# A change to a kernel

A Trainium2 kernel in raw Bass. Each change is traced through the code before it is run; then its result is given, and at the end why.

## The inputs

From the reference program:

~~~python
kernel_name = 'mk_xattn_seq_d1_seqx_r4_cb2d96'
~~~

The reference program's inputs, by name, type and shape:

~~~text
x: float32 [16, 512, 256]
ctx_1024: float32 [16, 1601, 256]
L0_xattn_Wq: float32 [256, 256]
L0_xattn_bq: float32 [256]
L0_xattn_Wk: float32 [256, 256]
L0_xattn_bk: float32 [256]
L0_xattn_Wv: float32 [256, 256]
L0_xattn_bv: float32 [256]
L0_xattn_Wo: float32 [256, 256]
L0_xattn_bo: float32 [256]
L0_xattn_W1: float32 [256, 1024]
L0_xattn_b1: float32 [1024]
L0_xattn_W2: float32 [1024, 256]
L0_xattn_b2: float32 [256]
L0_xattn_ln_q_g: float32 [256]
L0_xattn_ln_q_b: float32 [256]
L0_xattn_ln_ff_g: float32 [256]
L0_xattn_ln_ff_b: float32 [256]
~~~

## The kernel

This version passes the check below. Parts that the changes do not touch are left out, as marked.

~~~python
from contextlib import ExitStack
import concourse.bass as bass
from concourse import mybir
F32 = mybir.dt.float32
F32R = mybir.dt.float32r
I32 = mybir.dt.int32
ACT = mybir.ActivationFunctionType
ALU = mybir.AluOpType
AX = mybir.AxisListType
P = 128
B, LQ, D = 16, 512, 256
LK = 1601
H, DH = 16, 16
FF = 1024
EPS = 1e-5
KC = D // P
FM = FF // P
KT = (LK + P - 1) // P
LAST = LK - (KT - 1) * P
CHUNK = 512
NCH = (LK + CHUNK - 1) // CHUNK
QT = LQ // P
HH = H // 2
UNITS = KT * 2
PARTS = 2
K_ROWS = (0, 0, 1)
Q_ROWS = (0, 1, 0)
STACK = 16 * len(K_ROWS)
ROWS = STACK + PARTS
HALF = 64
PAIRS = HH // 2
VH = DH + 1
VW = VH * (HH - 1) + 32
QH = LQ // 2
PLACED = 2 * 4 * len(K_ROWS)
N_LOADS = 5 + 7 + 2 + 8
def keys_in(t):
    return P if t < KT - 1 else LAST
def width(c):
    return min(CHUNK, LK - c * CHUNK)
def tiles_in(c):
    return range(4 * c, min(4 * c + 4, KT))
PREPARE = (
    [(0, 1, "v", 0), (2, 3, "v", 1), (4, 5, "v", 2), (11, 11, "v", 3)],
    [(u, u, "ctx", (n // KC, n % KC)) for n, u in enumerate((0, 1, 2, 3, 5, 6, 7, 8))]
    + [(12, 13, "k", 0), (14, 15, "k", 1), (16, 17, "k", 2), (18, 18, "k", 3), (19, 19, "x", 0), (20, 20, "x", 1),
       (24, 24, "q", 0)],
# ... lines 48 to 50 left out
PREPARED = ((0, 1), (1, 0), (1, 0), (1, 1))
FINISH = (
    [(7, 9, "wo", 0), (18, 18, "h", 0), (20, 21, "wo", 1), (24, 24, "w1", (0, 0))],
    [(10, 10, "w1", (0, 1))],
    [(8, 8, "w1", (0, 2)), (10, 10, "w1", (0, 3)), (13, 15, "w2", 0), (17, 17, "h", 1), (18, 19, "w1", (1, 0)),
     (20, 21, "w1", (1, 1))],
    [(11, 12, "w1", (1, 2)), (14, 15, "w1", (1, 3)), (18, 20, "w2", 1)],
)
TURN = [(22, 22, "turn", 0)]
def in_order(*lists):
    return sorted(sum(lists, []), key=lambda step: step[:2])
FIRST = tuple(in_order(p, TURN) for p in PREPARE)
BOTH = tuple(in_order(p, f, TURN) for p, f in zip(PREPARE, FINISH))
LAST_BATCH = (BOTH[0],) + tuple(in_order(f, TURN) for f in FINISH[1:3]) + (FINISH[3],)
PER_BATCH = sum(map(len, BOTH))
BEFORE = sum(len(PREPARE[q]) for q in (1, 2, 3)) + 1
LATER = BEFORE + sum(map(len, FIRST)) - PER_BATCH
EPILOGUE = FINISH[0] + FINISH[1] + FINISH[2] + FINISH[3]
def starts(first, quarters):
    return [first + sum(map(len, quarters[:q])) for q in range(4)]
def at(steps, u):
    return [(n, kind, arg) for n, (_, last, kind, arg) in enumerate(steps) if last == u]
def index(steps, kind, arg):
    return [step[2:] for step in steps].index((kind, arg))
def products(kind, arg):
    if kind in ("v", "ctx"):
        c = arg if kind == "v" else arg[0]
        return [(t, kc) for t in tiles_in(c) for kc in (range(KC) if kind == "v" else [arg[1]])]
    first, second = {"turn": (1, 1), "x": (QT, 1), "k": (1, KC), "q": (1, KC), "wo": (2, 4), "h": (KC, 2), "w1": (2, KC), "w2": (2, FM)}[kind]
    return [(i, j) for i in range(first) for j in range(second)]
def products_at(steps, u):
    found = []
    for n, (first, last, kind, arg) in enumerate(steps):
        todo, units = products(kind, arg), last - first + 1
        for k, product in enumerate(todo):
            if first + k * units // len(todo) == u:
                found.append((n, kind, arg, product, k, k == len(todo) - 1))
    return found
M_ROWS = QT * 4
TAIL = width(NCH - 1) + 1
M_STEPS = [step for p in range(2) for step in
           [(e, p, t, c) for t in range(QT) for c in range(NCH - 1) for e in range(2)] + [(e, p, None, None) for e in range(2)]]
PER_TILE = len(M_STEPS) // KT
assert PER_TILE * KT == len(M_STEPS) and len(M_STEPS) % 2 == 0
M_END = 20
OWN = M_END // 2 * PER_TILE
EARLY = len(M_STEPS) - OWN
MAX_PHASE = 0.5
FIRST_MAXIMA = 26
STAGES = 3
X_UNIT = 4
def maxima(b, q, slot):
    ahead, m = (1, EARLY + slot) if slot < OWN else (2, slot - OWN)
    if isinstance(b, int) and b == B - 1 and q + ahead >= 4:
        return None
    return b + (q + ahead) // 4, (q + ahead) % 4, m
PARTNER = (1, 0, 1, 0)
def plan(steps):
    units = []
    for t in range(KT):
        for n, u in enumerate((2 * t, 2 * t + 1)):
            unit = []
            for k in (2 * n, 2 * n + 1):
                unit += [("scores", PARTNER[k]), ("max", PER_TILE * t + k)]
            units.append(unit + [("pv", None)] * n + [("side", product) for product in products_at(steps, u)])
    return units
def wait(eng, sem, value):
    if not (isinstance(value, int) and value <= 0):
        eng.wait_ge(sem, value)
class Tally:
    def __init__(self, sem):
        self.sem, self.start, self.here, self.loop = sem, 0, 0, None
    def inc(self, ins):
        self.here += 1
        ins.then_inc(self.sem, 1)
    @property
    def value(self):
        if self.loop is None:
            return self.start + self.here
        i, per = self.loop
        return i * per + (self.start - per + self.here)
    def enter(self, i, per):
        self.start, self.here, self.loop = self.start + self.here, 0, (i, per)
    def leave(self, rounds):
        assert self.here == self.loop[1], f"a round counts {self.here}"
        self.start, self.here, self.loop = self.start + self.here * rounds, 0, None
DVE_SEQ_PER_BATCH = 54
POOL_SEQ_PER_BATCH = 56
def xattn_kernel(nc, x, ctx, wq, bq, wk, bk, wv, bv, wo, bo, w1, b1, w2, b2, gq, cq, gf, cf, out):
    with ExitStack() as stack:
        def sb(name, shape, dt=F32):
            return stack.enter_context(nc.sbuf_tensor(name, shape, dt))
        def sem(name):
            return stack.enter_context(nc.semaphore(name))
        ident = sb("ident", [P, P])
        wq_sb = sb("wq_sb", [P, KC, D])
        wk_sb = sb("wk_sb", [P, KC, D])
        wv_sb = sb("wv_sb", [P, KC, D])
        wo_pad = sb("wo_pad", [P, 4, D])
        w1_sb = sb("w1_sb", [P, KC, FF])
        w2_sb = sb("w2_sb", [P, FM, D])
        bq_c = sb("bq_c", [P, KC])
        bk_c = sb("bk_c", [P, KC])
        bv_pad = sb("bv_pad", [P, 4])
        b1_c = sb("b1_c", [P, FM])
        half_b1 = sb("half_b1", [P, FM])
        gq_c, cq_c, gf_c, cf_c = (sb(n, [P, KC]) for n in ("gq_c", "cq_c", "gf_c", "cf_c"))
        bo_row = sb("bo_row", [P, D])
        b2_row = sb("b2_row", [P, D])
        ctx_nat = sb("ctx_nat", [P, 2, 4, D])
        ctxT = sb("ctxT", [P, KC, LK])
        x_nat = sb("x_nat", [P, QT, D])
        qnT = sb("qnT", [P, KC, LQ])
        whole = sb("whole", [P, 2, CHUNK])
        k_parts = sb("k_parts", [P, PARTS, LK], F32R)
        q_parts = sb("q_parts", [P, PARTS, LQ], F32R)
        k_stack = [sb(f"k_stack{s}", [P, PAIRS, LK], F32R) for s in range(2)]
        q_stack = [sb(f"q_stack{s}", [P, PAIRS, LQ], F32R) for s in range(2)]
        v_sb = [sb(f"v_sb{s}", [P, KT, VW]) for s in range(2)]
        chunk_max = sb("chunk_max", [P, M_ROWS, NCH])
        neg_max = sb("neg_max", [P, M_ROWS])
        neg_parts = sb("neg_parts", [P, PARTS, M_ROWS], F32R)
# ... lines 173 to 175 left out
        denom = sb("denom", [P, LQ])
        inverse = sb("inverse", [P, LQ // 32])
        attT = sb("attT", [P, 4, LQ])
        stats = sb("stats", [P, QT, 6])
        moments = sb("moments", [P, QT, 2])
        rstd, half_var, newton = (sb(n, [P, QT]) for n in ("rstd", "half_var", "newton"))
        resid = [sb(f"resid{i}", [P, 2, D]) for i in range(2)]
        h_nat = sb("h_nat", [P, 2, D])
        hT = sb("hT", [P, KC, QH])
        tanh_sb = sb("tanh_sb", [P, 2 * QH])
        ffT = sb("ffT", [P, FM, QH])
        scores = stack.enter_context(nc.psum_tensor("scores", [P, 4 * LQ], F32))
        o_ps = stack.enter_context(nc.psum_tensor("o_ps", [P, LQ], F32))
        side = stack.enter_context(nc.psum_tensor("side", [P, CHUNK], F32))
        rows_ps = stack.enter_context(nc.psum_tensor("rows_ps", [P, 2, CHUNK], F32))
        loaded = sem("loaded")
        zeroed = sem("zeroed")
        ident_made = sem("ident_made")
        bv_spread = sem("bv_spread")
        bo_product = sem("bo_product")
        bo_made = sem("bo_made")
        setup_done = sem("setup_done")
        ones_set = sem("ones_set")
        ctx_landed = [sem(f"ctx_landed{i}") for i in range(2)]
        x_landed = sem("x_landed")
        x_guessed = sem("x_guessed")
        h_guessed = sem("h_guessed")
        xn_ready = sem("xn_ready")
        side_ready = sem("side_ready")
        side_read = sem("side_read")
        split = sem("split")
        pool_seq = sem("pool_seq")
        placed = [sem(f"placed{g}") for g in range(4)]
        scores_ready = sem("scores_ready")
        exp_done = sem("exp_done")
        pv_done = sem("pv_done")
        o_copied = sem("o_copied")
        inverted = sem("inverted")
        att_ready = sem("att_ready")
        rows_ready = sem("rows_ready")
        rows_read = sem("rows_read")
        max_negated = sem("max_negated")
        shift_landed = sem("shift_landed")
        resid_landed = [sem(f"resid_landed{i}") for i in range(2)]
        resid_ready = sem("resid_ready")
        h_ready = sem("h_ready")
        mlp_biased = sem("mlp_biased")
        silu_done = sem("silu_done")
        y_stored = [sem(f"y_stored{i}") for i in range(2)]
        dve_seq = sem("dve_seq")
        passed = sem("passed")
        def wait_apart(eng, sem, value):
            wait(eng, sem, value)
            if not isinstance(value, int):
                eng.sem_inc(passed, 1)
        def step_value(start, k):
            b, c = start
            return b * PER_BATCH + (c + k + 1)
        def per_quarter(n, b, q, more):
            return b * (4 * n) + (n * q + more)
        def walk(eng, prologue, quarter, epilogue, tallies=()):
            prologue()
            for q, c in enumerate(starts(BEFORE, FIRST)):
                quarter(0, q, (0, c), FIRST[q])
            for b in range(1, B - 1):
                for q, c in enumerate(starts(LATER, BOTH)):
                    quarter(b, q, (b, c), BOTH[q])
            for q, c in enumerate(starts(LATER, LAST_BATCH)):
                quarter(B - 1, q, (B - 1, c), LAST_BATCH[q])
            epilogue((B - 1, LATER + sum(map(len, LAST_BATCH))))
        block = stack.enter_context(nc.Block())
        @block.sync
        def _(sp):
            def column(dst, src, n):
                with nc.allow_non_contiguous_dma(reason="a bias, once"):
                    sp.dma_start(dst[:, 0:n], src.rearrange("(c p) -> p c", p=P)).then_inc(loaded, 16)
            def load_ctx(b, c):
                if c < NCH - 1:
                    src = ctx[b, CHUNK * c:CHUNK * (c + 1), :].rearrange("(t p) d -> p t d", p=P)
                    sp.dma_start(ctx_nat[:, c % 2, :, :], src).then_inc(ctx_landed[c % 2], 16)
                else:
                    sp.dma_start(ctx_nat[0:LAST, c % 2, 0, :], ctx[b, CHUNK * c:LK, :]).then_inc(ctx_landed[c % 2], 16)
            def load_x(b):
                sp.dma_start(x_nat[:, :, :], x[b].rearrange("(t p) d -> p t d", p=P)).then_inc(x_landed, 16)
            def load_resid(b, hf):
                wait_apart(sp, y_stored[hf], b * 16)
                sp.dma_start(resid[hf][:, :, :], x[b, QH * hf:QH * (hf + 1), :].rearrange("(t p) d -> p t d", p=P))\
                    .then_inc(resid_landed[hf], 16)
            def place(dst, src, rows, g):
                for slot, part in enumerate(rows):
                    for h in range(4 * (g % 2), 4 * (g % 2) + 4):
                        first = HALF * (h % 2) + 16 * slot
                        sp.dma_start(dst[first:first + 16, h // 2, :].bitcast(F32),
                                     src[16 * h:16 * h + 16, part, :].bitcast(F32)).then_inc(placed[g], 16)
            def fill_stacks(b, s):
                wait_apart(sp, scores_ready, per_quarter(UNITS, b, 2 * s - 2, 0))
                wait_apart(sp, split, b * 10 + (5 * s + 4))
                place(k_stack[s], k_parts, K_ROWS, 2 * s)
                wait_apart(sp, split, b * 10 + (5 * s + 5))
                place(q_stack[s], q_parts, Q_ROWS, 2 * s)
                place(k_stack[s], k_parts, K_ROWS, 2 * s + 1)
                place(q_stack[s], q_parts, Q_ROWS, 2 * s + 1)
            def place_shift(q, start, k):
                wait_apart(sp, side_read, step_value(start, k))
                g = q % 2
                for e in range(2):
                    for i in range(PARTS):
                        row, first = HALF * e + STACK + i, M_ROWS * i + 2 * QT * e
                        sp.dma_start(q_stack[q // 2][row:row + 1, 2 * g:2 * g + 2, :].bitcast(F32)
                                     .rearrange("o p (t k) -> o (p t) k", t=QT),
                                     shift_parts[first:first + 2 * QT, :].bitcast(F32))\
                            .then_inc(shift_landed, 16)
            def store_y(b, hf, start, k):
                wait_apart(sp, side_read, step_value(start, k))
                sp.dma_start(out[b, QH * hf:QH * (hf + 1), :].rearrange("(t p) d -> p t d", p=P), resid[hf][:, :, :])\
                    .then_inc(y_stored[hf], 16)
            def prologue():
                sp.dma_start(wk_sb[:, :, :], wk.rearrange("(c p) n -> p c n", p=P)).then_inc(loaded, 16)
                load_ctx(0, 0)
                load_ctx(0, 1)
# ... lines 296 to 304 left out
                for j in range(4):
                    rows = wo.rearrange("(g j d) n -> j d g n", g=4, j=4)[j]
                    sp.dma_start(wo_pad[32 * j:32 * j + 16, :, :], rows).then_inc(loaded, 16)
                    with nc.allow_non_contiguous_dma(reason="a bias, once"):
                        sp.dma_start(bv_pad[32 * j:32 * j + 16, :], bv.rearrange("(g j d) -> j d g", g=4, j=4)[j])\
                            .then_inc(loaded, 16)
                for c in (2, 3):
                    sp.wait_ge(side_ready, index(PREPARE[1], "ctx", (c - 2, KC - 1)) + 1)
                    load_ctx(0, c)
                sp.wait_ge(ones_set, 4)
                fill_stacks(0, 0)
                place_shift(0, (0, BEFORE - 1), 0)
            def quarter(b, q, start, steps):
                last = isinstance(b, int) and b == B - 1
                kinds = [step[2:] for step in steps]
# ... lines 320 to 323 left out
                if q == 1 and not last:
# ... lines 325 to 327 left out
                    for c in (2, 3):
                        wait_apart(sp, side_ready, step_value(start, kinds.index(("ctx", (c - 2, KC - 1)))))
                        load_ctx(b + 1, c)
                if q == 2:
# ... lines 332 to 341 left out
            def epilogue(start):
                load_resid(B - 1, 1)
                for hf in range(2):
                    store_y(B - 1, hf, start, index(EPILOGUE, "w2", hf))
                for hf in range(2):
                    sp.wait_ge(y_stored[hf], 16 * B)
            walk(sp, prologue, quarter, epilogue)
        @block.gpsimd
        def _(pool):
            seq = Tally(pool_seq)
            def read_parts(b, s, start, k, use):
                n, w = 5 * s + use, width(use) if use < NCH else LQ
                parts, off = (k_parts, CHUNK * use) if use < NCH else (q_parts, 0)
                pool.wait_ge(side_read, step_value(start, k))
                nc.gpsimd.tensor_tensor(parts[:, 1, off:off + w], whole[:, n % 2, 0:w],
                                        parts[:, 0, off:off + w].bitcast(F32), ALU.subtract).then_inc(split, 1)
            def follow(ins):
                seq.inc(ins)
                wait_apart(pool, pool_seq, seq.value)
            def normalise(src, dst, tiles, ready):
                y, v, t = rstd[:, 0:tiles], half_var[:, 0:tiles], newton[:, 0:tiles]
                for _ in range(3):
                    follow(nc.gpsimd.tensor_tensor(t, y, y, ALU.mult))
                    follow(nc.gpsimd.tensor_tensor(t, t, v, ALU.mult))
                    follow(nc.gpsimd.tensor_scalar(t, t, 1.5, None, ALU.add))
                    follow(nc.gpsimd.tensor_tensor(y, y, t, ALU.mult))
                for n in range(tiles):
                    last = nc.gpsimd.tensor_scalar(dst[:, n, :], src[:, n, :], moments[:, n, 0:1], rstd[:, n:n + 1],
                                                   ALU.subtract, ALU.mult)
                last.then_inc(ready, 1)
            def normalise_x(b):
                pool.wait_ge(x_guessed, b + 1)
                normalise(x_nat, x_nat, QT, xn_ready)
            def normalise_sum(b, hf):
                pool.wait_ge(h_guessed, b * 2 + (hf + 1))
                normalise(resid[hf], h_nat, 2, h_ready)
            def add_output_bias(b, hf):
                pool.wait_ge(resid_landed[hf], b * 16 + 16)
                nc.gpsimd.tensor_tensor(resid[hf][:, :, :], resid[hf][:, :, :],
                                        bo_row[:, :].unsqueeze(1).broadcast_to((P, 2, D)),
                                        ALU.add).then_inc(resid_ready, 1)
            def add_mlp_bias(b, hf):
                pool.wait_ge(h_ready, b * 2 + (hf + 1))
                nc.gpsimd.tensor_tensor(resid[hf][:, :, :], resid[hf][:, :, :],
                                        b2_row[:, :].unsqueeze(1).broadcast_to((P, 2, D)),
                                        ALU.add).then_inc(mlp_biased, 1)
            def scale_group(b, q):
                pool.wait_ge(inverted, per_quarter(1, b, q, 1))
                nc.gpsimd.tensor_tensor(attT[:, q, :], o_sb[:, :], denom[:, :], ALU.mult).then_inc(att_ready, 1)
            def splits(b, s, start, steps):
                for k, (_, _, kind, arg) in enumerate(steps):
                    if kind in ("k", "q"):
                        read_parts(b, s, start, k, arg if kind == "k" else NCH)
            def prologue():
                pool.memset(wo_pad[:, :, :], 0.0).then_inc(zeroed, 1)
                pool.memset(bv_pad[:, :], 0.0).then_inc(zeroed, 1)
                pool.memset(ident[:, :], 0.0).then_inc(ident_made, 1)
# ... lines 399 to 407 left out
                for q, (_, s) in ((1, PREPARED[1]), (2, PREPARED[2]), (3, PREPARED[3])):
                    splits(0, s, (0, n), PREPARE[q])
                    n += len(PREPARE[q])
            def quarter(b, q, start, steps):
                kinds = [step[2:] for step in steps]
                ahead, s = PREPARED[q]
# ... lines 414 to 429 left out
            def epilogue(start):
                scale_group(B - 1, 3)
                for hf in range(2):
                    add_output_bias(B - 1, hf)
                for hf in range(2):
                    normalise_sum(B - 1, hf)
                    add_mlp_bias(B - 1, hf)
            walk(pool, prologue, quarter, epilogue, [(seq, POOL_SEQ_PER_BATCH)])
        @block.scalar
        def _(act):
            def side_step(b, s, start, k, kind, arg):
                if kind in ("wo", "w2"):
                    return
                act.wait_ge(side_ready, step_value(start, k))
                if kind == "ctx":
                    c, kc = arg
                    last = nc.scalar.copy(ctxT[:, kc, CHUNK * c:CHUNK * c + width(c)], side[:, 0:width(c)])
                elif kind == "turn":
                    last = nc.scalar.copy(shift_parts[:, :], side[0:PARTS * M_ROWS, 0:P])
                elif kind == "x":
                    last = nc.scalar.activation(qnT[:, arg, :], side[:, :], ACT.Identity, bias=cq_c[:, arg:arg + 1],
                                                scale=gq_c[:, arg:arg + 1])
                elif kind == "h":
                    for kc in range(KC):
                        last = nc.scalar.activation(hT[:, kc, :], side[:, QH * kc:QH * (kc + 1)], ACT.Identity,
                                                    bias=cf_c[:, kc:kc + 1], scale=gf_c[:, kc:kc + 1])
                elif kind == "v":
                    if arg == 0:
                        wait(act, pv_done, per_quarter(KT, b, 2 * s - 2, 0))
                    tiles, rows = tiles_in(arg), keys_in(tiles_in(arg)[-1])
                    dst = v_sb[s][0:rows, tiles[0]:tiles[-1] + 1, 0:VH * HH].rearrange("p t (h e) -> p t h e", e=VH)
                    last = nc.scalar.copy(dst[:, :, :, 0:DH], side[0:rows, 0:P * len(tiles)].rearrange(
                        "p (t h e) -> p t h e", t=len(tiles), e=DH))
                elif kind in ("k", "q"):
                    use = arg if kind == "k" else NCH
                    n, w = 5 * s + use, width(use) if use < NCH else LQ
                    parts, off = (k_parts, CHUNK * use) if kind == "k" else (q_parts, 0)
                    bias, scale = (bk_c[:, s:s + 1], 1.0) if kind == "k" else (bq_c[:, s:s + 1], 1.0 / DH ** 0.5)
                    if kind == "k" and arg == 0:
                        for g in (2 - 2 * s, 3 - 2 * s):
                            wait(act, placed[g], (b + s) * (16 * PLACED))
                    wait(act, split, b * 10 + (n - 1))
                    nc.scalar.activation(whole[:, n % 2, 0:w], side[:, 0:w], ACT.Identity, bias=bias, scale=scale)
                    last = nc.scalar.activation(parts[:, 0, off:off + w], side[:, 0:w], ACT.Identity, bias=bias,
                                                scale=scale)
                else:
                    hf, m2 = arg
                    if m2 > 0:
                        act.wait_ge(silu_done, b * 8 + (4 * hf + m2))
                    for half in range(2):
                        m = 2 * m2 + half
                        cols = slice(QH * half, QH * (half + 1))
                        nc.scalar.activation(ffT[:, m, :], side[:, cols], ACT.Identity, bias=half_b1[:, m:m + 1],
                                             scale=0.5)
                        last = nc.scalar.activation(tanh_sb[:, cols], side[:, cols], ACT.Tanh,
                                                    bias=half_b1[:, m:m + 1], scale=0.5)
                last.then_inc(side_read, 1)
            def copy_group(b, q):
                act.wait_ge(pv_done, per_quarter(KT, b, q, KT))
                wait(act, att_ready, per_quarter(1, b, q, 0))
                nc.scalar.copy(o_sb[:, :], o_ps[:, :]).then_inc(o_copied, 1)
            def prologue():
# ... lines 492 to 502 left out
                side_step(0, 0, (0, n), 0, "turn", 0)
            def quarter(b, q, start, steps):
                ahead, s = PREPARED[q]
                for u in range(UNITS):
                    t, pair = u // 2, u % 2
                    rows = keys_in(t)
                    if u == 2:
                        if q > 0:
                            copy_group(b, q - 1)
                        elif not (isinstance(b, int) and b == 0):
                            copy_group(b - 1, 3)
                    act.wait_ge(scores_ready, per_quarter(UNITS, b, q, u + 1))
                    if pair == 0:
                        wait(act, pv_done, per_quarter(KT, b, q, t - 1))
                    nc.scalar.activation(probs[0:rows, (q + t) % 2, 2 * LQ * pair:2 * LQ * (pair + 1)],
                                         scores[0:rows, 2 * LQ * pair:2 * LQ * (pair + 1)], ACT.Exp)\
# ... lines 519 to 524 left out
            def epilogue(start):
                copy_group(B - 1, 3)
                for k, (_, _, kind, arg) in enumerate(EPILOGUE):
                    side_step(B - 1, None, start, k, kind, arg)
            walk(act, prologue, quarter, epilogue)
        @block.vector
        def _(dve):
            seq = Tally(dve_seq)
            def link(ins):
                seq.inc(ins)
                dve.wait_ge(dve_seq, seq.value)
            def take_moments(src, tiles, stage, guessed, free):
                y, v = rstd[:, 0:tiles], half_var[:, 0:tiles]
# ... lines 538 to 540 left out
                elif stage == 1:
                    for semaphore, value in free:
                        wait_apart(dve, semaphore, value)
                    wait_apart(dve, dve_seq, seq.value)
                    for n in range(tiles):
                        seq.inc(nc.vector.bn_aggr(moments[:, n, :], stats[:, n, :]))
                else:
                    dve.wait_ge(dve_seq, seq.value)
                    link(nc.vector.tensor_scalar(v, moments[:, 0:tiles, 1], EPS, None, ALU.add))
                    link(nc.vector.tensor_scalar(y.bitcast(I32), v.bitcast(I32), -0.5, float(0x5F3759DF),
                                                 ALU.mult, ALU.add))
                    nc.vector.tensor_scalar(v, v, -0.5, None, ALU.mult).then_inc(guessed, 1)
            def add_step(b, start, k, kind, hf):
                dve.wait_ge(side_ready, step_value(start, k))
                if kind == "wo":
                    dve.wait_ge(resid_ready, b * 2 + (hf + 1))
                else:
                    dve.wait_ge(mlp_biased, b * 2 + (hf + 1))
                nc.vector.tensor_tensor(resid[hf][:, :, :], side[:, :].rearrange("p (t d) -> p t d", d=D),
                                        resid[hf][:, :, :], ALU.add).then_inc(side_read, 1)
            def sum_moments(b, start, k, hf, stage):
                if stage == 0:
                    dve.wait_ge(side_read, step_value(start, k))
                epilogue_half = isinstance(b, int) and b == B - 1 and hf == 0
                free = [(h_ready, b * 2 + hf)] if hf or epilogue_half else [(xn_ready, b + 2)]
                take_moments(resid[hf], 2, stage, h_guessed, free)
            def finish_silu(b, start, k, arg):
                hf, m2 = arg
                dve.wait_ge(side_read, step_value(start, k))
                z = ffT[:, 2 * m2:2 * m2 + 2, :].rearrange("p m q -> p (m q)")
                nc.vector.scalar_tensor_tensor(z, tanh_sb[:, :], 1.0, z, ALU.add, ALU.mult).then_inc(silu_done, 1)
            def x_moments(b, stage):
                if stage == 0:
                    dve.wait_ge(x_landed, b * 16 + 16)
                free = [] if isinstance(b, int) and b == 0 else \
                    [(xn_ready, 1)] if isinstance(b, int) and b == 1 else [(h_ready, (b - 1) * 2)]
                take_moments(x_nat, QT, stage, x_guessed, free)
            def invert_denominators(b, q, stage):
                blocks = denom[:, :].rearrange("p (c r) -> p c r", r=32)
                if stage == 0:
                    dve.wait_ge(o_copied, per_quarter(1, b, q, 1))
                    seq.inc(nc.vector.transpose(denom[:, :], o_sb[:, :]))
                else:
                    dve.wait_ge(dve_seq, seq.value)
                    link(nc.vector.reciprocal(inverse[:, :], blocks[:, :, DH]))
                    nc.vector.transpose(blocks, inverse[:, :].unsqueeze(2).broadcast_to((P, LQ // 32, 32)))\
                        .then_inc(inverted, 1)
            def read_rows(b, q, m):
                e, p, t, c = M_STEPS[m]
                r = 2 * QT * e + QT * p
                dve.wait_ge(rows_ready, per_quarter(len(M_STEPS), b, q, m + 1))
                if c is None:
                    dst = chunk_max[:, r:r + QT, NCH - 1]
                    src = rows_ps[:, m % 2, 0:QT * TAIL].rearrange("p (r k) -> p r k", k=TAIL)
                else:
                    dst, src = chunk_max[:, r + t, c:c + 1], rows_ps[:, m % 2, :]
                nc.vector.tensor_reduce(dst, src, AX.X, ALU.max).then_inc(rows_read, 1)
            def negate_maxima(b, q):
                dve.wait_ge(rows_read, per_quarter(len(M_STEPS), b, q, len(M_STEPS)))
                link(nc.vector.tensor_reduce(neg_max[:, :], chunk_max[:, :, :], AX.X, ALU.max, negate=True))
                link(nc.vector.tensor_copy(neg_parts[:, 0, :], neg_max[:, :]))
                nc.vector.tensor_tensor(neg_parts[:, 1, :], neg_max[:, :], neg_parts[:, 0, :].bitcast(F32),
                                        ALU.subtract).then_inc(max_negated, 1)
            def prologue():
# ... lines 605 to 610 left out
                for g in range(4):
                    nc.vector.tensor_scalar(probs[:, 0, P * g:P * (g + 1)], ones, bv_pad[:, g:g + 1], None,
                                            ALU.mult).then_inc(bv_spread, 1)
                dve.wait_ge(bo_product, 1)
                nc.vector.tensor_tensor(bo_row[:, :], o_ps[:, 0:D], bo_row[:, :], ALU.add).then_inc(bo_made, 1)
                for stage in range(STAGES):
                    x_moments(0, stage)
                for m in range(len(M_STEPS)):
                    read_rows(0, 0, m)
                negate_maxima(0, 0)
                for m in range(EARLY):
                    read_rows(0, 1, m)
            def quarter(b, q, start, steps):
                first, last = (isinstance(b, int) and b == n for n in (0, B - 1))
                bm, qm = (b, q + 1) if q < 3 else (b + 1, 0)
                for u, work in enumerate(plan(steps)):
                    slots = [slot for kind, slot in work if kind == "max" and maxima(b, q, slot)]
                    for slot in slots[:1]:
                        read_rows(*maxima(b, q, slot))
                    if u in (2, 3) and not (first and q == 0):
                        invert_denominators(*((b, q - 1) if q > 0 else (b - 1, 3)), u - 2)
                    if q == 1 and not last and X_UNIT <= u < X_UNIT + STAGES:
                        x_moments(b + 1, u - X_UNIT)
                    for k, kind, arg in at(steps, u - 1):
                        if kind == "w1":
                            finish_silu(b - 1, start, k, arg)
                    for k, (_, end, kind, arg) in enumerate(steps):
                        if kind == "wo" and end < u < end + STAGES:
                            sum_moments(b - 1, start, k, arg, u - end)
                    for slot in slots[1:]:
                        read_rows(*maxima(b, q, slot))
                    if u == M_END - 1 and not (last and q == 3):
                        negate_maxima(bm, qm)
                    for k, kind, arg in at(steps, u):
                        if kind in ("wo", "w2"):
                            add_step(b - 1, start, k, kind, arg)
                        if kind == "wo":
                            sum_moments(b - 1, start, k, arg, 0)
            def epilogue(start):
                for stage in range(2):
                    invert_denominators(B - 1, 3, stage)
                for k, (_, _, kind, arg) in enumerate(EPILOGUE):
                    if kind in ("wo", "w2"):
                        add_step(B - 1, start, k, kind, arg)
                    if kind == "wo":
                        for stage in range(STAGES):
                            sum_moments(B - 1, start, k, arg, stage)
                    if kind == "w1":
                        finish_silu(B - 1, start, k, arg)
            walk(dve, prologue, quarter, epilogue, [(seq, DVE_SEQ_PER_BATCH)])
        @block.tensor
        def _(pe):
            def side_product(b, s, start, k, kind, arg, product, n, last):
                i, j = product
                if n == 0:
                    wait(pe, side_read, step_value(start, k - 1))
                    if kind == "ctx":
                        pe.wait_ge(ctx_landed[arg[0] % 2], b * 32 + 16 * (arg[0] // 2 + 1))
                    elif kind == "turn":
                        pe.wait_ge(max_negated, b)
                    elif kind == "x":
                        pe.wait_ge(xn_ready, b + 1)
                    elif kind == "wo":
                        pe.wait_ge(att_ready, b * 4 + 4)
                    elif kind == "h":
                        pe.wait_ge(h_ready, b * 2 + (arg + 1))
                    elif kind == "w2":
                        pe.wait_ge(silu_done, b * 8 + 4 * (arg + 1))
                if kind == "ctx":
                    c, rows = arg[0], keys_in(i)
                    t = i - 4 * c
                    ins = nc.tensor.transpose(side[:, P * t:P * t + rows], ctx_nat[0:rows, c % 2, t, P * j:P * (j + 1)],
                                              ident[0:rows, 0:rows])
                elif kind == "turn":
                    ins = nc.tensor.transpose(side[0:PARTS * M_ROWS, 0:P],
                                              neg_parts[:, :, :].bitcast(F32).rearrange("p a r -> p (a r)"), ident[:, :])
                elif kind == "x":
                    ins = nc.tensor.transpose(side[:, P * i:P * (i + 1)], x_nat[:, i, P * arg:P * (arg + 1)], ident[:, :])
                elif kind == "k":
                    ins = nc.tensor.matmul(side[:, 0:width(arg)], wk_sb[:, j, P * s:P * (s + 1)],
                                           ctxT[:, j, CHUNK * arg:CHUNK * arg + width(arg)],
                                           start=(j == 0), stop=(j == KC - 1))
                elif kind == "q":
                    ins = nc.tensor.matmul(side[:, :], wq_sb[:, j, P * s:P * (s + 1)], qnT[:, j, :],
                                           start=(j == 0), stop=(j == KC - 1))
                elif kind == "v":
                    rows, t = keys_in(i), i - 4 * arg
                    ins = nc.tensor.matmul(side[0:rows, P * t:P * (t + 1)], ctxT[:, j, P * i:P * i + rows],
                                           wv_sb[:, j, P * s:P * (s + 1)], start=(j == 0), stop=(j == KC - 1))
                elif kind == "wo":
                    q0 = QH * arg + P * i
                    ins = nc.tensor.matmul(side[:, D * i:D * (i + 1)], attT[:, j, q0:q0 + P], wo_pad[:, j, :],
                                           start=(j == 0), stop=(j == 3))
                elif kind == "h":
                    ins = nc.tensor.transpose(side[:, QH * i + P * j:QH * i + P * (j + 1)], h_nat[:, j, P * i:P * (i + 1)],
                                              ident[:, :])
                elif kind == "w1":
                    m = 2 * arg[1] + i
                    ins = nc.tensor.matmul(side[:, QH * i:QH * (i + 1)], w1_sb[:, j, P * m:P * (m + 1)], hT[:, j, :],
                                           start=(j == 0), stop=(j == KC - 1))
                else:
                    ins = nc.tensor.matmul(side[:, D * i:D * (i + 1)], ffT[:, j, P * i:P * (i + 1)], w2_sb[:, j, :],
                                           start=(j == 0), stop=(j == FM - 1))
                if last:
                    ins.then_inc(side_ready, 1)
            def side_step(b, s, start, k, kind, arg):
                todo = products(kind, arg)
                for n, product in enumerate(todo):
                    side_product(b, s, start, k, kind, arg, product, n, n == len(todo) - 1)
            def make_rows(b, q, m):
                e, p, t, c = M_STEPS[m]
                s, pair, rows = q // 2, 2 * (q % 2) + p, slice(HALF * e, HALF * e + STACK)
                if m == 0:
                    pe.wait_ge(placed[q], (b + 1) * (16 * PLACED))
                wait(pe, rows_read, per_quarter(len(M_STEPS), b, q, m - 1))
                for tile in [t] if c is not None else range(QT):
                    k0, w, d0 = (CHUNK * c, CHUNK, 0) if c is not None else (LK - TAIL, TAIL, TAIL * tile)
                    last = nc.tensor.matmul(rows_ps[:, m % 2, d0:d0 + w], q_stack[s][rows, pair, P * tile:P * (tile + 1)],
                                            k_stack[s][rows, pair, k0:k0 + w], start=True, stop=True)
                last.then_inc(rows_ready, 1)
            def make_scores(b, q, u, n, first):
                t, s = u // 2, q // 2
                if first:
                    if u == 0:
                        pe.wait_ge(shift_landed, per_quarter(16 * 2 * PARTS, b, q, 16 * 2 * PARTS))
                    wait(pe, exp_done, per_quarter(UNITS, b, q, u - 1))
                j, pair, rows = 2 * (u % 2) + n, 2 * (q % 2) + u % 2, slice(HALF * n, HALF * n + ROWS)
                ins = nc.tensor.matmul(scores[0:keys_in(t), LQ * j:LQ * (j + 1)],
                                       k_stack[s][rows, pair, P * t:P * t + keys_in(t)], q_stack[s][rows, pair, :],
                                       start=True, stop=True)
                if not first:
                    ins.then_inc(scores_ready, 1)
            def multiply_v(b, q, t):
                pe.wait_ge(exp_done, per_quarter(UNITS, b, q, 2 * t + 2))
                if t == 0:
                    wait(pe, o_copied, per_quarter(1, b, q, 0))
                    if isinstance(b, int) and b == q == 0:
                        pe.wait_ge(bo_made, 1)
                rows = keys_in(t)
                for j in range(4):
                    col = VH * (4 * (q % 2) + j)
                    last = nc.tensor.matmul(o_ps[32 * j:32 * j + 32, :], v_sb[q // 2][0:rows, t, col:col + 32],
                                            probs[0:rows, (q + t) % 2, LQ * j:LQ * (j + 1)],
                                            start=(t == 0), stop=(t == KT - 1))
                last.then_inc(pv_done, 1)
            def prologue():
                pe.wait_ge(ident_made, 2)
                n, m = 0, 0
                for q in (1, 2, 3):
                    for k, (_, _, kind, arg) in enumerate(PREPARE[q]):
                        if (q, kind, arg) == (1, "k", 0):
                            pe.wait_ge(ones_set, 4)
                            pe.wait_ge(loaded, 16 * N_LOADS)
                            pe.wait_ge(bv_spread, 4)
                            for g in range(4):
                                last = nc.tensor.matmul(o_ps[:, 0:D], probs[:, 0, P * g:P * (g + 1)], wo_pad[:, g, :],
                                                        start=(g == 0), stop=(g == 3))
                            last.then_inc(bo_product, 1)
                        if q == 3:
                            while m < FIRST_MAXIMA + 5 * k:
                                make_rows(0, 0, m)
                                m += 1
                        side_step(0, PREPARED[q][1], (0, n), k, kind, arg)
                    n += len(PREPARE[q])
                for m in range(m, len(M_STEPS)):
                    make_rows(0, 0, m)
                side_step(1, None, (0, BEFORE - 1), 0, "turn", 0)
                for m in range(EARLY):
                    make_rows(0, 1, m)
            def quarter(b, q, start, steps):
                bm, qm = (b, q + 1) if q < 3 else (b + 1, 0)
                ahead, s = PREPARED[q]
                for u, work in enumerate(plan(steps)):
                    for what, arg in work:
                        if what == "scores":
                            make_scores(b, q, u, arg, arg == PARTNER[0])
                        elif what == "max":
                            if maxima(b, q, arg):
                                make_rows(*maxima(b, q, arg))
                        elif what == "side":
                            kind = arg[1]
                            if kind == "turn":
                                side_product(per_quarter(1, bm, qm, 1), None, start, *arg)
                            elif kind in ("wo", "h", "w1", "w2"):
                                side_product(b - 1, None, start, *arg)
                            else:
                                side_product(b + ahead, s, start, *arg)
                        elif u > 1:
                            multiply_v(b, q, u // 2 - 1)
                        elif q > 0:
                            multiply_v(b, q - 1, KT - 1)
                        elif not (isinstance(b, int) and b == 0):
                            multiply_v(b - 1, 3, KT - 1)
            def epilogue(start):
                multiply_v(B - 1, 3, KT - 1)
                for k, (_, _, kind, arg) in enumerate(EPILOGUE):
                    side_step(B - 1, None, start, k, kind, arg)
            walk(pe, prologue, quarter, epilogue)
_W = "L0_xattn_"
_INS = ["x", "ctx_1024", _W + "Wq", _W + "bq", _W + "Wk", _W + "bk", _W + "Wv", _W + "bv", _W + "Wo", _W + "bo",
        _W + "W1", _W + "b1", _W + "W2", _W + "b2", _W + "ln_q_g", _W + "ln_q_b", _W + "ln_ff_g", _W + "ln_ff_b"]
def kernel(**inputs):
    import numpy as np
    import concourse.bacc as bacc
    from concourse.bass_utils import run_bass_kernel_spmd
    nc = bacc.Bacc("TRN2", target_bir_lowering=False, num_devices=1)
    arrays, args = {}, []
    for name in _INS:
        a = np.ascontiguousarray(inputs[name])
        arrays[f"in_{name}"] = a
        args.append(nc.dram_tensor(f"in_{name}", a.shape, mybir.dt.from_np(a.dtype), kind="ExternalInput").ap())
    args.append(nc.dram_tensor("out", (B, LQ, D), F32, kind="ExternalOutput").ap())
    xattn_kernel(nc, *args)
    return run_bass_kernel_spmd(nc, [arrays], core_ids=[0]).results[0]["out"]
~~~

## The check

Each version is built for the chip and then run in the instruction-level simulator with its race detector on. The run must end, and the outputs must be finite and agree with the reference within bounds. A version can fail by a data race, a semaphore race, a deadlock, NaN or inf, wrong values, a read of memory that it has not written, or a refusal by the build. The simulator fills memory that was never written with NaN and refuses most reads of bytes that still belong to an earlier tile. The race detector takes semaphore waits and drains, with what follows from them, as order. Queue order serves between TensorE's matmuls and transposes, except in the row-tile case below; on another engine it does not order a compute instruction's write after an earlier compute instruction's read, whatever the distance. It also counts as data races, when nothing orders them, two engines on one PSUM bank and 32-partition quadrant, reads included; two matmuls from different row tiles of one tiling mode into one bank and quadrant; and two Pool instructions in which different Q7 cores both read or both write the same 16 partitions, the cores being counted from each operand's start partition. A wait on an engine's compute instruction covers its earlier compute instructions. Most reads of SBUF or PSUM bytes last written under another tensor's name are refused, padding included.

## Change 1, to the kernel above

~~~diff
--- before.py
+++ after.py
@@ -104,15 +104,21 @@
     if isinstance(b, int) and b == B - 1 and q + ahead >= 4:
         return None
     return b + (q + ahead) // 4, (q + ahead) % 4, m
-PARTNER = (1, 0, 1, 0)
+HALVED = ("k", "q", "v", "wo", "w1")
 def plan(steps):
     units = []
     for t in range(KT):
         for n, u in enumerate((2 * t, 2 * t + 1)):
-            unit = []
-            for k in (2 * n, 2 * n + 1):
-                unit += [("scores", PARTNER[k]), ("max", PER_TILE * t + k)]
-            units.append(unit + [("pv", None)] * n + [("side", product) for product in products_at(steps, u)])
+            todo = products_at(steps, u)
+            halved = [product for product in todo if product[1] in HALVED]
+            whole = [product for product in todo if product[1] not in HALVED]
+            with_upper, with_lower = halved[:(len(halved) + 1) // 2], halved[(len(halved) + 1) // 2:]
+            unit = [("scores", 0)]
+            unit += [("half", (1, product)) for product in with_upper[:1]]
+            unit += [("max", PER_TILE * t + 2 * n), ("scores", 1)]
+            unit += [("half", (0, product)) for product in with_upper[:1]]
+            unit += [("max", PER_TILE * t + 2 * n + 1)]
+            units.append(unit + [("pv", None)] * n + [("side", product) for product in halved[1:] + whole])
     return units
 def wait(eng, sem, value):
     if not (isinstance(value, int) and value <= 0):
@@ -660,9 +666,11 @@
             walk(dve, prologue, quarter, epilogue, [(seq, DVE_SEQ_PER_BATCH)])
         @block.tensor
         def _(pe):
-            def side_product(b, s, start, k, kind, arg, product, n, last):
+            def side_product(b, s, start, k, kind, arg, product, n, last, half=None):
                 i, j = product
-                if n == 0:
+                rs = slice(0, P) if half is None else slice(HALF * half, HALF * half + HALF)
+                opens, closes = half != 0, half != 1
+                if n == 0 and opens:
                     wait(pe, side_read, step_value(start, k - 1))
                     if kind == "ctx":
                         pe.wait_ge(ctx_landed[arg[0] % 2], b * 32 + 16 * (arg[0] // 2 + 1))
@@ -687,31 +695,31 @@
                 elif kind == "x":
                     ins = nc.tensor.transpose(side[:, P * i:P * (i + 1)], x_nat[:, i, P * arg:P * (arg + 1)], ident[:, :])
                 elif kind == "k":
-                    ins = nc.tensor.matmul(side[:, 0:width(arg)], wk_sb[:, j, P * s:P * (s + 1)],
-                                           ctxT[:, j, CHUNK * arg:CHUNK * arg + width(arg)],
-                                           start=(j == 0), stop=(j == KC - 1))
+                    ins = nc.tensor.matmul(side[:, 0:width(arg)], wk_sb[rs, j, P * s:P * (s + 1)],
+                                           ctxT[rs, j, CHUNK * arg:CHUNK * arg + width(arg)],
+                                           start=(j == 0 and opens), stop=(j == KC - 1 and closes))
                 elif kind == "q":
-                    ins = nc.tensor.matmul(side[:, :], wq_sb[:, j, P * s:P * (s + 1)], qnT[:, j, :],
-                                           start=(j == 0), stop=(j == KC - 1))
+                    ins = nc.tensor.matmul(side[:, :], wq_sb[rs, j, P * s:P * (s + 1)], qnT[rs, j, :],
+                                           start=(j == 0 and opens), stop=(j == KC - 1 and closes))
                 elif kind == "v":
                     rows, t = keys_in(i), i - 4 * arg
-                    ins = nc.tensor.matmul(side[0:rows, P * t:P * (t + 1)], ctxT[:, j, P * i:P * i + rows],
-                                           wv_sb[:, j, P * s:P * (s + 1)], start=(j == 0), stop=(j == KC - 1))
+                    ins = nc.tensor.matmul(side[0:rows, P * t:P * (t + 1)], ctxT[rs, j, P * i:P * i + rows],
+                                           wv_sb[rs, j, P * s:P * (s + 1)], start=(j == 0 and opens), stop=(j == KC - 1 and closes))
                 elif kind == "wo":
                     q0 = QH * arg + P * i
-                    ins = nc.tensor.matmul(side[:, D * i:D * (i + 1)], attT[:, j, q0:q0 + P], wo_pad[:, j, :],
-                                           start=(j == 0), stop=(j == 3))
+                    ins = nc.tensor.matmul(side[:, D * i:D * (i + 1)], attT[rs, j, q0:q0 + P], wo_pad[rs, j, :],
+                                           start=(j == 0 and opens), stop=(j == 3 and closes))
                 elif kind == "h":
                     ins = nc.tensor.transpose(side[:, QH * i + P * j:QH * i + P * (j + 1)], h_nat[:, j, P * i:P * (i + 1)],
                                               ident[:, :])
                 elif kind == "w1":
                     m = 2 * arg[1] + i
-                    ins = nc.tensor.matmul(side[:, QH * i:QH * (i + 1)], w1_sb[:, j, P * m:P * (m + 1)], hT[:, j, :],
-                                           start=(j == 0), stop=(j == KC - 1))
+                    ins = nc.tensor.matmul(side[:, QH * i:QH * (i + 1)], w1_sb[rs, j, P * m:P * (m + 1)], hT[rs, j, :],
+                                           start=(j == 0 and opens), stop=(j == KC - 1 and closes))
                 else:
                     ins = nc.tensor.matmul(side[:, D * i:D * (i + 1)], ffT[:, j, P * i:P * (i + 1)], w2_sb[:, j, :],
                                            start=(j == 0), stop=(j == FM - 1))
-                if last:
+                if last and closes:
                     ins.then_inc(side_ready, 1)
             def side_step(b, s, start, k, kind, arg):
                 todo = products(kind, arg)
@@ -783,18 +791,19 @@
                 for u, work in enumerate(plan(steps)):
                     for what, arg in work:
                         if what == "scores":
-                            make_scores(b, q, u, arg, arg == PARTNER[0])
+                            make_scores(b, q, u, arg, arg == 0)
                         elif what == "max":
                             if maxima(b, q, arg):
                                 make_rows(*maxima(b, q, arg))
-                        elif what == "side":
+                        elif what in ("side", "half"):
+                            half, arg = arg if what == "half" else (None, arg)
                             kind = arg[1]
                             if kind == "turn":
-                                side_product(per_quarter(1, bm, qm, 1), None, start, *arg)
+                                side_product(per_quarter(1, bm, qm, 1), None, start, *arg, half)
                             elif kind in ("wo", "h", "w1", "w2"):
-                                side_product(b - 1, None, start, *arg)
+                                side_product(b - 1, None, start, *arg, half)
                             else:
-                                side_product(b + ahead, s, start, *arg)
+                                side_product(b + ahead, s, start, *arg, half)
                         elif u > 1:
                             multiply_v(b, q, u // 2 - 1)
                         elif q > 0:
~~~

### Trace

1. The diff, hunk by hunk.
- Hunk 1: `PARTNER` is replaced by `HALVED`. `plan` now emits scores 0, half 1 of the first halved product, max slot `2n`, scores 1, half 0 of that product, max slot `2n+1`, then pv, then `halved[1:] + whole`. This touches the TensorE order and the `work` list that VectorE reads.
- Hunk 2: `side_product` gains `half`, `rs`, `opens`, `closes`. The waits on `side_read` and others are issued only when `opens`.
- Hunk 3: the k, q, v, wo and w1 matmuls contract over partitions `rs`; `start` and `stop` are gated; `side_ready` is incremented only when `closes`. All write the single bank `side`.
- Hunk 4: the first scores matmul is `arg == 0`; "half" entries are dispatched to `side_product`.

2. Scores order. Before, `PARTNER[k]` gave 1 then 0 in each unit; now 0 then 1. `first` is true for n = 0, which carries the waits on `shift_landed` and `exp_done`; n = 1 carries `scores_ready`. `j = 2 * (u % 2) + n` selects bank j of `scores`, 512 fp32 columns each, so the two row tiles (partitions 0-49 and 64-113) write different banks. One increment per unit remains, on the later matmul.

3. VectorE's use of `plan`. `slots = [slot for kind, slot in work if kind == "max" ...]` unpacks pairs; a "half" entry is a pair too. PER_TILE is 52 / 13 = 4, and slots stay `4t + 2n` and `4t + 2n + 1`, as k gave before. Nothing moves for that engine.

4. Flags. For half 1: `opens` true, `closes` false, rs = 64:128. For half 0: `opens` false, `closes` true, rs = 0:64. For v tile 0, j = 0: half 1 has `start=True`, half 0 accumulates, then j = 1 runs whole with `stop=True`. The sum is the full 128-row contraction. `last and closes` fires once per step, so `side_ready` counts are unchanged. Operands starting at partition 64 with 64 rows are a legal tile position, both operands starting alike, and the bytes read are those the whole matmul read.

5. Does `halved[1:] + whole` reorder steps inside a unit? In FIRST[0] only v, one step per unit, and turn at unit 22 appear. In PREPARE[1] with TURN the unit ranges are disjoint: ctx at 0-8, k at 12-18, x at 19 and 20, turn 22, q 24. PREPARE[2] and PREPARE[3] are left out, so units holding two steps there cannot be traced. In the visible lists the step order holds.

6. Does hoisting the opening half create a cycle? Take FIRST[0], unit 2: step 1 (v, 1) opens between scores 0 and scores 1 and waits for `side_read` of step 0. Step 0's last product was issued at the end of unit 1. ScalarE's loop line that calls `side_step` is left out. With `at(steps, u)` semantics step 0 belongs to unit 1, whose exp needs only `scores_ready` of unit 1, already issued. The printed lines show no cycle; a placement of that copy after the exp of unit 2 cannot be judged from them. For wo, VectorE's `add_step` runs at `at(steps, u)`, and the `read_rows` of that unit need only slots already made.

7. Two row tiles in one bank. The two halves write the same `side[0:128, 0:128]` bytes, bank and all four quadrants, from row tile 64 and row tile 0, both in the 64-row mode. The Trainium skill, "PSUM — Partial Sum Buffer", states that different row tiles may not access one bank at once, that software must synchronise them, and that the outcome is a collision error or wrong sums. The check also withdraws queue order across row tiles. The question is whether a semaphore chain orders half 0 after half 1.

8. The instructions between them, batch 0, quarter 0, unit 0 (step 0 spans units 0-1, eight products, `0 + k*2//8`, so k = 0..3 in unit 0):
- half 1 of product (0, 0), no increment;
- `make_rows` for slot 0: OWN = 10·4 = 40, EARLY = 12, so it is `make_rows(0, 1, 12)`, with `wait(pe, rows_read, 52·1 + 11 = 63)`;
- scores 1, not `first`, so no wait;
- half 0, not `opens`, so no wait.
The only wait is on `rows_read`.

9. What that wait covers. `rows_read` reaching 63 means VectorE has done 52 reads for quarter 0 and m = 0..10 of quarter 1. Read m = 10 waited for `rows_ready` 52 + 11, the increment on `make_rows(0, 1, 10)` in the prologue. That matmul precedes half 1, so the chain says nothing about half 1. A wait on an engine's compute instruction covers its earlier compute instructions, not later ones.

10. Middle and late trips. In unit u the first slot has m = 12 + 2u and waits for the read of m − 2, made in the previous unit. VectorE's position at that read can depend only on TensorE work issued up to unit u − 1, since its own waits there are `rows_ready` and earlier steps. For unit 12 of quarter 1 (k, 0, j = 0) m = 36 waits on the read of m = 34, produced in unit 11. In the last batch, where `maxima` returns None, no wait lies between at all. The gap exists at every halved product.

11. Could the intervening matmuls give order by a mode change? `make_rows` contracts STACK = 48 rows and `make_scores` ROWS = 50 rows, starting at 0 or 64, which fit the same 64-row tiling. With m = 12, e = 0, so the rows matmul is on tile 0 into `rows_ps`, and scores 1 is on tile 64 into `scores` bank 1. No full-array matmul separates the halves. The Trainium skill, "TensorE: Matmul & The Clock Gate", says matmuls complete in program order but that different row tiles run concurrently; finishing order does not exclude overlap in one bank. The pair is unordered: a bank conflict on `side`.

12. Remaining places. After half 0, `halved[1:]` runs whole with `rs = 0:128`, a different tiling mode in queue order. The prologue and epilogue use `side_step` with `half=None` and behave as before. No buffer, space or dtype changes. In `rows_ps`, bank `m % 2` matches e, so each bank keeps its own row tile.

13. Weighing. Counts, flags and values hold. A deadlock from the hoisted wait is not shown by the printed lines and would arise no earlier than unit 2. The row-tile conflict on `side` is present on every schedule and is first met in unit 0 of the first quarter of batch 0, between `ctxT[64:128]`·`wv_sb[64:128]` and `ctxT[0:64]`·`wv_sb[0:64]`. The forecast is a data race.

Verdict before the run: it fails with a data race (chance of passing: 9 in 100).

### Result

The version failed with a data race.

~~~text
PsumBankConflict: PSUM bank conflict (core 0): PE WRITE(side) and the earlier PE WRITE(side) both use PSUM bank 5, partitions 0-31, and nothing orders them: the earlier instruction is PE instruction #163 and engine PE is only synchronized with PE instructions through #160. PSUM collision: two Tensor Engine matmuls from different row tiles (stationary operands at SBUF partitions 64 and 0, tiling mode 64x128) write the same PSUM bank quadrant (partitions 0-127 and 0-127) without ordering. The PE array runs different row tiles of one tiling mode concurrently; on trn2 this is NRT error 1004 (PSUM_COLLISION) at 4 or more fp32 columns per matmul and silently wrong sums at 1-2 columns.
Prior Instruction I-19646 :  PE Matmult wait:S[side_read]>=25 out=[dt.float32@side_set:[[512, 128], [1, 128]]] in=[dt.float32@wv_sb_set+32896:[[512, 64], [1, 128]], dt.float32@ctxT_set+204928:[[3202, 64], [1, 128]]] start_tensor_calc=True stop_tensor_calc=False tile_size=(64, 128) tile_position=(64, 0) 
Current Instruction I-19650 :  PE Matmult out=[dt.float32@side_set:[[512, 128], [1, 128]]] in=[dt.float32@wv_sb_set+128:[[512, 64], [1, 128]], dt.float32@ctxT_set:[[3202, 64], [1, 128]]] start_tensor_calc=False stop_tensor_calc=False tile_size=(64, 128) tile_position=(0, 0) 
~~~

## Trying a fix

Steps 7 to 11 found this: I-19646 is half 1 at (64, 0), I-19650 half 0 at (0, 0), both writing `side`, bank 5. PE is synchronized only through #160, before #163. Half 0, and the next unit's half 1, each need a wait on the preceding half.

~~~diff
--- before.py
+++ after.py
@@ -231,4 +231,5 @@
         dve_seq = sem("dve_seq")
         passed = sem("passed")
+        half_done = sem("half_done")
         def wait_apart(eng, sem, value):
             wait(eng, sem, value)
@@ -667,8 +668,11 @@
         @block.tensor
         def _(pe):
+            halves = Tally(half_done)
             def side_product(b, s, start, k, kind, arg, product, n, last, half=None):
                 i, j = product
                 rs = slice(0, P) if half is None else slice(HALF * half, HALF * half + HALF)
                 opens, closes = half != 0, half != 1
+                if half is not None:
+                    wait(pe, half_done, halves.value)
                 if n == 0 and opens:
                     wait(pe, side_read, step_value(start, k - 1))
@@ -722,4 +726,6 @@
                 if last and closes:
                     ins.then_inc(side_ready, 1)
+                elif half is not None:
+                    halves.inc(ins)
             def side_step(b, s, start, k, kind, arg):
                 todo = products(kind, arg)
~~~

Each half waits for all earlier counted halves. A half 0 of a step's last product counts on `side_ready` instead, and the next step's `side_read` wait covers it. Each new increment follows a wait for all earlier ones, so no count runs ahead. These waits concern issued matmuls only and add no cycle. The remaining risk is the hoisted `side_read` wait before scores 1, which could deadlock with ScalarE's left-out copy placement. Chance of passing: 80 in 100.

The patched version passed the check.

The run confirms that chaining the halves through `half_done` closes the fault in the simulator, without a deadlock; the patched version was not run on a chip. It cures the fault and keeps the split, giving up overlap between halves. The cause's "each need a wait" is too wide: a half 1 that opens a step is already ordered by `side_read`. No run tested the wait before half 1 alone.

## Why change 1 failed

The rule, stated by the Trainium skill, "PSUM — Partial Sum Buffer": matmuls from different row tiles of one tiling mode must not write one bank and quadrant unsynchronised; queue order does not suffice. In the passing kernel each product that the change halves was one 128-row matmul, so queue order protected `side`.

On a chip an overlap at this width gives error 1004; whether the halves overlap with two matmuls between them is not run.

The trace in hindsight. Steps 7 to 9 decided it: the two halves share `side`, and the `rows_read` wait reaches only a prologue matmul.

Step 10 is false in "In unit u the first slot has m = 12 + 2u": that holds for u < 20; from slot OWN = 40 on, m = 2u − 40, for the quarter two ahead, and at m = 0 `make_rows` also waits on `placed[q]`.

The trace looked inside one unit only. In a `k` step over units 12 and 13, half 0 of unit 12 and half 1 of unit 13 also come from different row tiles, with no `side_read` wait between them.

Steps 5 and 6 rested on left-out lines. The deadlock doubt of step 6 is settled for the simulator: the patched version still opens the half right after the first scores matmul and runs to the end.

To carry over. When a 128-row contraction is split into 64-row halves that accumulate into one PSUM bank, look for a semaphore incremented on the first half's matmul, or a later one, and waited on before the second, or for a drain between them; follow each wait lying between the halves back to the matmul it really covers. Then check the last half of one product against the first half of the next in the same way.
